# A change to a kernel

A Trainium2 kernel in Tile. Each change is traced through the code before it is run; then its result is given, and at the end why.

## The inputs

From the reference program:

~~~python
kernel_name = 'mk_gps_d2_gnn_r32_2c89e6'
~~~

The reference program's inputs, by name, type and shape:

~~~text
x: float32 [3125, 256]
src: int32 [53125]
dst: int32 [53125]
edge_type_64: int32 [53125]
edge_weight: float32 [53125]
L0_gnn_W: float32 [256, 256]
L0_gnn_b: float32 [256]
L0_mix_W_qkv: float32 [256, 768]
L0_mix_b_qkv: float32 [768]
L0_mix_W_out: float32 [256, 256]
L0_mix_b_out: float32 [256]
L0_ffn_router_w: float32 [32, 256]
L0_ffn_router_b: float32 [32]
L0_ffn_W1: float32 [32, 256, 64]
L0_ffn_b1: float32 [32, 64]
L0_ffn_W2: float32 [32, 64, 256]
L0_ffn_b2: float32 [32, 256]
L1_gnn_query_emb: float32 [256]
L1_gnn_Wq: float32 [256, 256]
L1_gnn_bq: float32 [256]
L1_gnn_Wk: float32 [256, 256]
L1_gnn_bk: float32 [256]
L1_gnn_Wv: float32 [256, 256]
L1_gnn_bv: float32 [256]
L1_gnn_rel_w: float32 [64, 64]
L1_gnn_Wo: float32 [256, 256]
L1_gnn_bo: float32 [256]
L1_gnn_gamma: float32 [256]
L1_gnn_beta: float32 [256]
L1_mix_W_qkv: float32 [256, 384]
L1_mix_W_out: float32 [128, 256]
L1_mix_b_out: float32 [256]
L1_ffn_W_gat: float32 [256, 16]
L1_ffn_att_src: float32 [4, 4]
L1_ffn_att_dst: float32 [4, 4]
L1_ffn_b_gat: float32 [16]
L1_ffn_ln_gamma: float32 [16]
L1_ffn_ln_beta: float32 [16]
L1_ffn_W1: float32 [4, 256, 512]
L1_ffn_b1: float32 [4, 512]
L1_ffn_W2: float32 [4, 512, 256]
L1_ffn_b2: float32 [4, 256]
L1_ffn_edge_index: int32 [2, 32768]
~~~

## The kernel

This version passes the check below. Parts that the changes do not touch are left out, as marked.

~~~python
import math
from contextlib import ExitStack
import numpy as np
import concourse.bacc as bacc
import concourse.bass as bass
import concourse.tile as tile
from concourse import mybir
from concourse.bass_utils import run_bass_kernel_spmd
from concourse.masks import make_identity
F32 = mybir.dt.float32
BF16 = mybir.dt.bfloat16
I32 = mybir.dt.int32
AF = mybir.ActivationFunctionType
OP = mybir.AluOpType
AX = mybir.AxisListType
PSUM = bass.MemoryType.PSUM
DRAM = bass.MemoryType.DRAM
P = 128
N = 3125
D = 256
KB = D // P
NT = 25
NP = NT * P
# ... lines 24 to 26 left out
C = 416
# ... lines 28 to 39 left out
SLOTS = [38, 25, 23, 22, 21, 20, 20, 19, 19, 18, 18, 17, 17, 17, 16, 16, 15, 15, 15, 14, 13, 13, 12, 11, 10]
# ... lines 41 to 47 left out
class Net:
    def __init__(self, ctx, tc, ins, out):
        self.tc, self.nc, self.a, self.out = tc, tc.nc, ins, out
        nc = self.nc
        self.const = const = ctx.enter_context(tc.tile_pool(name="const", bufs=1))
        self.dram = ctx.enter_context(tc.tile_pool(name="dram", bufs=1, space=DRAM))
        self.xs = const.tile([P, NT, D], F32, name="xs")
# ... lines 55 to 61 left out
        self.ident = const.tile([P, P], F32, name="ident")
# ... lines 63 to 71 left out
        self.before = const.tile([P, P], F32, name="before")
        nc.vector.tensor_scalar(self.before, self.iota, self.iotap, None, op0=OP.is_lt)
        self.ones = const.tile([P, P], F32, name="ones")
        nc.vector.memset(self.ones, 1.0)
        self.eps = const.tile([P, 2], F32, name="eps")
# ... lines 77 to 89 left out
    def layernorm(self, work, src, dst, rstd=None):
        nc = self.nc
        st = work.tile([P, 6], F32, name="ln_st")
        mv = work.tile([P, 2], F32, name="ln_mv")
        sd = work.tile([P, 2], F32, name="ln_sd")
# ... lines 95 to 99 left out
    def transpose_to(self, ps, src, dst):
        nc = self.nc
        pT = ps.tile([P, KB, P], F32, name="pT")
        for k in range(KB):
            nc.tensor.transpose(pT[:, k, :], src[:, k * P:(k + 1) * P], self.ident)
        nc.scalar.copy(dst, pT)
    def mm_rows(self, out, xT, w, bias=None):
# ... lines 107 to 145 left out
    def layer0(self):
# ... lines 147 to 150 left out
        with ExitStack() as ctx:
            big = ctx.enter_context(tc.tile_pool(name="l0_big", bufs=1))
            work = ctx.enter_context(tc.tile_pool(name="l0_work", bufs=3))
            xT = big.tile([P, KB, NP], F32, name="xT")
# ... lines 155 to 167 left out
            with tc.tile_pool(name="l0_ps1", bufs=2, space=PSUM) as ps:
                for t in range(NT):
                    xn = work.tile([P, D], F32, name="xn")
# ... lines 171 to 173 left out
                    py = ps.tile([P, D], F32, name="py")
# ... lines 175 to 180 left out
                    pw = ps.tile([P, D], F32, name="py")
# ... lines 182 to 185 left out
                pw = ps.tile([P, D], F32, name="py")
                self.mm_rows(pw[0:1], b_v.unsqueeze(2), w_o, b_o)
                nc.scalar.copy(b_vo, pw[0:1])
            with tc.tile_pool(name="l0_ps2", bufs=1, space=PSUM) as ps, \
# ... lines 190 to 192 left out
                for t in range(NT):
# ... lines 194 to 202 left out
                    st = work.tile([P, 2, 6], F32, name="mx_st")
                    mv = work.tile([P, 2, 2], F32, name="mx_mv")
# ... lines 205 to 208 left out
                    sd = work.tile([P, 3, 2], F32, name="mx_sd")
# ... lines 210 to 230 left out
                kv = big.tile([P, KB, D], F32, name="kv")
# ... lines 232 to 288 left out
                        at = ep.tile([P, D], F32, name="at", bufs=6)
                        nc.sync.dma_start(at, agg[k][t * P:(t + 1) * P, :])
                        nc.vector.tensor_add(self.xs[:, t, :], self.xs[:, t, :], at)
    def experts(self):
# ... lines 293 to 295 left out
        with ExitStack() as ctx:
            big = ctx.enter_context(tc.tile_pool(name="ex_big", bufs=1, reuse_waits="tile"))
            work = ctx.enter_context(tc.tile_pool(name="ex_work", bufs=3, reuse_waits="tile"))
# ... lines 299 to 306 left out
            xT = big.tile([P, KB, NP], F32, name="xT")
            lg = big.tile([P, NT, NE], F32, name="lg")
            oh = big.tile([P, NT, NE], F32, name="oh")
            ohT = big.tile([NE, NP], F32, name="ohT")
# ... lines 311 to 317 left out
            with tc.tile_pool(name="ex_ps1", bufs=2, space=PSUM, reuse_waits="tile") as ps:
                for t in range(NT):
                    xn = work.tile([P, D], F32, name="xn")
# ... lines 321 to 333 left out
                for a0 in range(0, NT, 4):
                    w = min(4, NT - a0)
                    pt = ps.tile([NE, 4, P], F32, name="pt")
# ... lines 337 to 341 left out
            with tc.tile_pool(name="ex_ps2", bufs=3, space=PSUM, reuse_waits="tile") as ps, \
                    tc.tile_pool(name="ex_h", bufs=1, reuse_waits="tile") as hp:
# ... lines 344 to 377 left out
    def segment_max(self, pool, ps, vals, first, dr, dstf, hi, lo, top):
        nc = self.nc
        for g in range(0, CB, 4):
# ... lines 381 to 398 left out
            pt = ps.tile([P, 4, NT, 5], F32, name="sm_pt")
# ... lines 400 to 415 left out
    def look_up(self, pool, ps, table, width, hi, ohr, out, g, n=4):
# ... lines 417 to 424 left out
    def layer1(self):
# ... lines 426 to 430 left out
        with ExitStack() as octx:
            keep = octx.enter_context(tc.tile_pool(name="l1_keep", bufs=1))
# ... lines 433 to 435 left out
            gam = self.load_row(keep, "gam", a["rel_gamma"], P)
# ... lines 437 to 455 left out
                xT = big.tile([P, KB, NP], F32, name="xT")
# ... lines 457 to 520 left out
            sc = keep.tile([P, C, 4], F32, name="sc")
            top = keep.tile([P, NT, 4], F32, name="top")
            nc.vector.memset(top, -BIG)
            with tc.tile_pool(name="l1_edge", bufs=2) as ep, \
                    tc.tile_pool(name="l1_ps3", bufs=2, space=PSUM) as ps:
# ... lines 526 to 594 left out
            with tc.tile_pool(name="l1_out", bufs=3) as work, \
                    tc.tile_pool(name="l1_ps5", bufs=2, space=PSUM) as ps:
                for t in range(NT):
# ... lines 598 to 612 left out
                    uT = work.tile([P, KB, P], F32, name="uT")
# ... lines 614 to 622 left out
    def routed(self):
# ... lines 624 to 627 left out
        with ExitStack() as octx:
            keep = octx.enter_context(tc.tile_pool(name="rt_keep", bufs=1))
            xT = keep.tile([P, KB, NP], F32, name="xT")
# ... lines 631 to 639 left out
            with ExitStack() as ctx:
# ... lines 641 to 657 left out
                with tc.tile_pool(name="rt_ps1", bufs=2, space=PSUM) as ps:
                    for t in range(NT):
                        xn = work.tile([P, D], F32, name="xn")
# ... lines 661 to 806 left out
class Fast(Net):
# ... lines 808 to 821 left out
    def mm_rows(self, out, xT, w, bias=None):
# ... lines 823 to 829 left out
    def prepare(self, ctx):
        tc, nc, a = self.tc, self.nc, self.a
        keep = ctx.enter_context(tc.tile_pool(name="pr_keep", bufs=1, reuse_waits="tile"))
# ... lines 833 to 844 left out
        self.later = keep.tile([3, 2], F32, name="later")
# ... lines 846 to 848 left out
        with ExitStack() as ctx:
            one = ctx.enter_context(tc.tile_pool(name="pr_one", bufs=1, reuse_waits="tile"))
            work = ctx.enter_context(tc.tile_pool(name="pr_work", bufs=4, reuse_waits="tile"))
            ps = ctx.enter_context(tc.tile_pool(name="pr_ps", bufs=1, space=PSUM, reuse_waits="tile"))
# ... lines 853 to 881 left out
            parts = one.tile([P, 5, NT + 1], BF16, name="parts")
# ... lines 883 to 916 left out
            slots = one.tile([P, NT], F32, name="slots")
# ... lines 918 to 935 left out
            for t in range(NT):
                xn = work.tile([P, D], F32, name="xn")
# ... lines 938 to 940 left out
    def ordered(self, one, ps, deg, parts, places=None):
# ... lines 942 to 953 left out
        NQ = 3
# ... lines 955 to 960 left out
        last = one.tile([P, NQ], F32, name="last")
        for q in range(NQ):
            ql = slice(q * Q * NT, (q + 1) * Q * NT)
            pt = ps.tile([P, 512], F32, name="g2a")
            pb = ps.tile([P, 512], F32, name="g2b")
            nc.tensor.matmul(pt[:, :Q * NT], onesb, oh[:, q * Q:(q + 1) * Q, :], start=True, stop=True)
            nc.tensor.matmul(pb[:, :Q * NT], since, oh[:, q * Q:(q + 1) * Q, :], start=True, stop=True)
            nc.vector.tensor_tensor_scan(flat[:, ql], pt[:, :Q * NT], nothing, carry, op0=OP.add, op1=OP.add)
            nc.vector.tensor_copy(last[:, q:q + 1], flat[:, (q + 1) * Q * NT - 1:(q + 1) * Q * NT])
            carry = last[:, q:q + 1]
# ... lines 971 to 975 left out
        rankf = places if places is not None else one.tile([P, 2, NT], F32, name="rankf")
# ... lines 977 to 986 left out
        for g in range(0, NT, G):
# ... lines 988 to 990 left out
            nc.vector.tensor_mul(
                what, hi[:, gs].unsqueeze(2).to_broadcast([P, G, NJ, NT]),
                parts[:, :, gs].rearrange("p j t -> p t j").unsqueeze(3).to_broadcast([P, G, NJ, NT]))
            for t in range(g, g + G):
                nc.tensor.matmul(placed, lo[:, t - g, :], what[:, t - g], start=(t == 0), stop=(t == NT - 1))
        at = one.tile([P, NJ, NT], F32, name="at")
        nc.vector.tensor_copy(at, placed)
        return at
    def sources(self, ctx):
        tc, nc, a = self.tc, self.nc, self.a
        B = 8
# ... lines 1002 to 1008 left out
        one = ctx.enter_context(tc.tile_pool(name="g2_one", bufs=1, reuse_waits="tile"))
        work = ctx.enter_context(tc.tile_pool(name="g2_work", bufs=2, reuse_waits="tile"))
        ps = ctx.enter_context(tc.tile_pool(name="g2_ps", bufs=1, space=PSUM, reuse_waits="tile"))
        dst = one.tile([P, C2], I32, name="dst2")
        slot = one.tile([P, C2], F32, name="slot2")
# ... lines 1014 to 1020 left out
        add = one.tile([P, NT, B + 1], F32, name="add2")
        nc.vector.memset(add, 0.0)
        on = one.tile([P, NT * (B + 1)], F32, name="on2")
        nc.vector.memset(on, 1.0)
        nc.vector.memset(on.rearrange("p (t c) -> p t c", t=NT)[:, :, 0:1], 0.0)
        yield
        for b in range(C2 // B):
# ... lines 1028 to 1030 left out
            part = work.tile([P, 2, B], I32, name="part2")
            nc.vector.tensor_scalar(part[:, 0], dst[:, bl], 7, None, op0=OP.logical_shift_right)
            nc.vector.tensor_scalar(part[:, 1], dst[:, bl], P - 1, None, op0=OP.bitwise_and)
            partf = work.tile([P, 3, B], F32, name="partf2")
            nc.vector.tensor_copy(partf[:, :2], part)
# ... lines 1036 to 1047 left out
            for i in range(0, B, 4):
                pt = ps.tile([P, 4, P], BF16, name="g2a")
                for j in range(4):
                    nc.tensor.transpose(pt[:, j, :], lo[:, i + j, :], self.identb)
                nc.scalar.copy(rw[:, i:i + 4], pt)
# ... lines 1053 to 1069 left out
            yield
# ... lines 1071 to 1074 left out
        nc.vector.tensor_scalar(over, slot, float(GS), None, op0=OP.is_ge)
        nc.vector.scalar_tensor_tensor(slot, dst, float(GS), slot, op0=OP.mult, op1=OP.add)
# ... lines 1077 to 1081 left out
    def source_order(self):
        tc, nc = self.tc, self.nc
        with tc.tile_pool(name="g2_end", bufs=1, reuse_waits="tile") as one,                 tc.tile_pool(name="g2_end_ps", bufs=1, space=PSUM, reuse_waits="tile") as ps:
            parts = one.tile([P, 5, NT], BF16, name="parts2")
            nc.vector.tensor_copy(parts[:, 0], self.iota[:, :NT])
            nc.vector.tensor_copy(parts[:, 1], self.iotap.to_broadcast([P, NT]))
            nc.vector.tensor_copy(parts[:, 2], self.deg2)
            nc.vector.tensor_copy(parts[:, 3:], self.place)
            at = self.ordered(one, ps, self.deg2, parts)
# ... lines 1091 to 1102 left out
    def source_lists(self):
# ... lines 1104 to 1106 left out
        after = mybir.DependencyInfo(mybir.DependencyClass.NoSync, mybir.DependencyReason.DATA)
        done = []
        for c in range(C2):
# ... lines 1110 to 1119 left out
            done.append(ins)
        self.last_scatters = done[-NCH:]
    def neighbours(self):
# ... lines 1123 to 1126 left out
        for t in range(NT):
            if SLOTS2[t]:
# ... lines 1129 to 1133 left out
                for to in self.last_scatters:
                    tc.add_manual_dep(ins.ins, to.name, wait, reason="the last scatters")
                self.nbrs.append(nb)
    def edges_of(self, t):
        nc = self.nc
        S = SLOTS[t]
# ... lines 1140 to 1151 left out
        S2 = S + S % 2
        typ = self.slotted.tile([P, S2], F32, name=f"typ{t}")
# ... lines 1154 to 1156 left out
        nc.vector.tensor_copy(typ, e3[:, 1, :S2])
# ... lines 1158 to 1162 left out
        self.voids.append(void)
        self.srcs.append(src)
        self.typs.append(typ)
        self.wts.append(wt)
    def relations(self, ctx):
        nc, a = self.nc, self.a
        HD, NR = 64, 64
        keep = ctx.enter_context(self.tc.tile_pool(name="rel_keep", bufs=1, side="right", reuse_waits="tile"))
# ... lines 1171 to 1182 left out
    def selectors(self, pool):
        nc = self.nc
        HD = 64
        S = max(SLOTS) + max(SLOTS) % 2
        self.sel = pool.tile([S, S, HD], BF16, name="sel")
        nc.vector.tensor_tensor(self.sel, self.iota[:S, :S].unsqueeze(2).to_broadcast([S, S, HD]),
                                self.iotap[:S].unsqueeze(2).to_broadcast([S, S, HD]), op=OP.is_equal)
        self.mod = pool.tile([P, 1], F32, name="mod")
        nc.vector.tensor_scalar(self.mod, self.iotap, float(HD), -float(HD), op0=OP.is_ge, op1=OP.mult)
        nc.vector.tensor_add(self.mod, self.mod, self.iotap)
# ... lines 1193 to 1199 stand in the diff
        return typT
# ... lines 1201 to 1207 stand in the diff
        ohT = pool.tile([P, 4, P], BF16, name="ohT", bufs=3)
        nc.vector.tensor_scalar(ohT[:, :n // 2], pt[:, :n // 2], self.mod, None, op0=OP.is_equal)
        return ohT
    def relation_rows(self, ps, t, ohT, g):
        nc = self.nc
        HD = 64
        n = min(8, SLOTS[t] + SLOTS[t] % 2 - g)
        pr = ps.tile([P, 8, HD], F32, name="pr", bufs=2)
        for i in range(n // 2):
            for k in range(3):
                nc.tensor.matmul(pr[:, 2 * i:2 * i + 2, :], ohT[:, i, :], self.relb[:, k],
                                 start=(k == 0), stop=(k == 2))
        return pr
    def slots(self, t, ep, eps, w_y):
        nc = self.nc
        S = SLOTS[t]
# ... lines 1224 to 1238 left out
        both = eps.tile([P, 2, D], F32, name="sums", bufs=2)
        for k in range(KB):
            nc.tensor.transpose(both[:, 0, k * P:(k + 1) * P], acc[:, k * P:(k + 1) * P], self.ident)
        nc.scalar.copy(aT, both[:, 0].rearrange("p (k n) -> p k n", k=KB))
        pg = both[:, 1]
        self.mm_rows(pg, aT, w_y)
        nc.vector.tensor_add(self.xs[:, t, :], self.xs[:, t, :], pg)
    def first_mixer(self, ctx, q2T, nq, kvo):
        tc, nc, a = self.tc, self.nc, self.a
        big = ctx.enter_context(tc.tile_pool(name="mx_big", bufs=1, reuse_waits="tile"))
        work = ctx.enter_context(tc.tile_pool(name="mx_work", bufs=3, reuse_waits="tile"))
        ps = ctx.enter_context(tc.tile_pool(name="mx_ps", bufs=1, space=PSUM, reuse_waits="tile"))
# ... lines 1251 to 1261 left out
        for c in range(KB):
            pw = ps.tile([P, D], F32, name="pqv")
            self.mm_rows(pw, w_vT[:, :, c * P:(c + 1) * P], w_o)
            nc.scalar.copy(w_vo[:, c, :], pw)
# ... lines 1266 to 1271 left out
        nc.scalar.copy(b_vo, pw[0:3])
# ... lines 1273 to 1276 left out
        for t in range(NT):
            r = rows(t)
            cols = slice(t * P, (t + 1) * P)
            xn = work.tile([P, D], F32, name="xn")
            self.layernorm(work, self.xs[:, t, :], xn)
            xT = work.tile([P, KB, P], F32, name="xT", bufs=2)
            self.transpose_to(ps, xn, xT)
# ... lines 1284 to 1289 left out
            nc.vector.tensor_add(self.xs[:, t, :], self.xs[:, t, :], pvo)
            st = work.tile([P, 2, 6], F32, name="mx_st")
            mv = work.tile([P, 2, 2], F32, name="mx_mv")
            nc.vector.bn_stats(st[:, 0, :], pq)
            nc.vector.bn_stats(st[:, 1, :], pkv[:, 0:D])
            for k in range(2):
                nc.vector.bn_aggr(mv[:, k, :], st[:, k, :])
            sd = work.tile([P, 3, 2], F32, name="mx_sd")
            nc.scalar.activation(sd[:, 0, :], mv[:, :, 1], AF.Sqrt, bias=self.eps[:, 1:2],
                                 scale=float(D))
            nc.vector.reciprocal(sd[:, 1, :], sd[:, 0, :])
            nc.vector.scalar_tensor_tensor(sd[:, 2, :], mv[:, :, 0], -1.0, sd[:, 1, :],
# ... lines 1302 to 1306 left out
            nc.scalar.activation(q2, pq, AF.Square, bias=sd[:, 2, 0:1], scale=sd[:, 1, 0:1])
            nc.scalar.activation(k2, pkv[:, 0:D], AF.Square, bias=sd[:, 2, 1:2],
                                 scale=sd[:, 1, 1:2])
            nc.scalar.copy(v, pkv[:, D:])
# ... lines 1311 to 1317 left out
        kv = big.tile([P, KB, D], F32, name="kv")
# ... lines 1319 to 1323 left out
        nc.scalar.activation(cn, csum, AF.Sqrt)
        nc.vector.tensor_scalar_max(cn, cn, 1e-12)
        nc.vector.reciprocal(cn, cn)
# ... lines 1327 to 1336 left out
        nc.scalar.activation(nq, nq, AF.Sqrt)
        nc.vector.tensor_scalar_max(nq, nq, 1e-12)
        nc.vector.reciprocal(nq, nq)
        nc.vector.tensor_scalar(nq, nq, 1.0 / math.sqrt(N), None, op0=OP.mult)
    def front(self, q2T, qT, kvtab, own):
# ... lines 1342 to 1344 left out
        with ExitStack() as ctx:
            big = ctx.enter_context(tc.tile_pool(name="l0_big", bufs=1, reuse_waits="tile"))
            ep = ctx.enter_context(tc.tile_pool(name="l0_edge", bufs=2, reuse_waits="tile"))
            eps = ctx.enter_context(tc.tile_pool(name="l0_eps", bufs=1, space=PSUM, reuse_waits="tile"))
# ... lines 1349 to 1352 left out
            for t in range(NT):
                nc.gpsimd.indirect_dma_start(
                    out=self.xs[:, t, :], out_offset=None, in_=a["x"],
                    in_offset=bass.IndirectOffsetOnAxis(ap=self.pidx[:, t:t + 1], axis=0))
            counted = self.sources(ctx)
            next(counted)
            with ExitStack() as mctx:
                self.first_mixer(mctx, q2T, nq, kvo)
            fb = ctx.enter_context(tc.tile_pool(name="ff_big", bufs=1, reuse_waits="tile"))
            fw = ctx.enter_context(tc.tile_pool(name="ff_work", bufs=2, reuse_waits="tile"))
            ps = ctx.enter_context(tc.tile_pool(name="ff_ps", bufs=1, space=PSUM, reuse_waits="tile"))
# ... lines 1364 to 1389 left out
            for w, n, n1, name in ((w_kv, 2 * D, 2 * D, "rel_bkv"), (w_qm, D, D + P, "rel_bq")):
# ... lines 1391 to 1399 left out
                biases.append(self.terms(fb, name, row))
            b_kv, b_qm = biases
            def chosen(ts, xT):
# ... lines 1403 to 1405 left out
                for j, t in enumerate(ts):
# ... lines 1407 to 1409 left out
                    nc.vector.scalar_tensor_tensor(self.xs[:, t, :], po, nq[:, t:t + 1],
                                                   self.xs[:, t, :], op0=OP.mult, op1=OP.add)
                    xn = fw.tile([P, D], F32, name="xn")
                    self.layernorm(fw, self.xs[:, t, :], xn)
                    self.transpose_to(ps, xn, xT[:, :, cols])
                    pl = ps.tile([P, NE], F32, name="pT")
# ... lines 1416 to 1424 left out
                ohT = fw.tile([NE, 512], F32, name="ohT", bufs=1)
                offT = fw.tile([NE, 512], BF16, name="offT", bufs=1)
                pt = ps.tile([NE, 4, P], F32, name="pT")
                for j in range(w):
                    nc.tensor.transpose(pt[:, j, :], oh[:, j, :], self.ident)
                nc.scalar.copy(ohT[:, :w * P].rearrange("e (j p) -> e j p", p=P), pt[:, :w, :])
                nc.vector.tensor_scalar(offT[:, :w * P], ohT[:, :w * P], -1.0, None, op0=OP.add)
                return ohT, offT
            def experts(ts, xT, ohT, offT):
                w = len(ts)
                n = w * P
                pos = [ps.tile([P, 2, D], F32, name="po", bufs=2) for _ in range((w + 1) // 2)]
                for j in range(w):
                    nc.tensor.matmul(pos[j // 2][:, j % 2], ohT[:, j * P:(j + 1) * P], b2,
                                     start=(j % 2 == 0), stop=False)
                for m in range(M):
# ... lines 1441 to 1446 left out
                    nc.scalar.activation(h[:, :n], ph[:, :n], AF.Relu, bias=b1[:, m:m + 1])
# ... lines 1448 to 1450 left out
                for j, t in enumerate(ts):
                    nc.vector.scalar_tensor_tensor(self.xs[:, t, :], pos[j // 2][:, j % 2], 0.0,
                                                   self.xs[:, t, :], op0=OP.max, op1=OP.add)
# ... lines 1454 to 1457 left out
            def projections(ts):
                n0, n = ts[0] * P, len(ts) * P
                xT = fw.tile([P, KB, 512], F32, name="xT")
                vm = fw.tile([P, 4, P], F32, name="vm", bufs=1)
                for j, t in enumerate(ts):
                    xq = fw.tile([P, 2 * D], F32, name="xq")
                    self.layernorm(fw, self.xs[:, t, :], xq[:, D:])
                    cols = slice(j * P, (j + 1) * P)
                    self.transpose_to(ps, xq[:, D:], xT[:, :, cols])
# ... lines 1467 to 1470 left out
                    kv = fw.tile([P, 2 * D], F32, name="kv")
                    nc.scalar.copy(kv[:, :D], pkv[:, :D])
                    nc.vector.tensor_copy(kv[:, D:], pkv[:, D:])
                    nc.scalar.activation(xq[:, :D], pqm[:, 0:D], AF.Copy, scale=64 ** -0.5)
                    nc.vector.tensor_copy(vm[:, j, :], pqm[:, D:])
                    self.stored.append(nc.gpsimd.indirect_dma_start(
                        out=kvtab[:, :], in_=kv, in_offset=None,
                        out_offset=bass.IndirectOffsetOnAxis(ap=self.pid[:, t:t + 1], axis=0)).ins)
                    nc.sync.dma_start(own[t * P:(t + 1) * P, :], xq)
# ... lines 1480 to 1482 left out
                nc.scalar.copy(qT[:, n0:n0 + n], pk[:, :n])
# ... lines 1484 to 1494 left out
                nc.scalar.activation(ek[:, :r], pk[:, :r], AF.Exp, bias=m[:, 0:1], accum_out=m[:, 1:2])
                pe = ps.tile([P, 4, P], F32, name="pT")
                ekT = fw.tile([P, 4, P], F32, name="h", bufs=3)
                for j in range(len(ts)):
                    nc.tensor.transpose(pe[:rows(ts[j]), j, :], ek[:, j * P:j * P + rows(ts[j])], self.ident)
                if ts[-1] == NT - 1:
                    nc.scalar.copy(ekT[:LAST, 0], pe[:LAST, 0])
                else:
                    nc.scalar.copy(ekT, pe)
                pc = ps.tile([P, P], F32, name="ph")
                for j, t in enumerate(ts):
# ... lines 1506 to 1515 left out
            for t0 in range(0, NT, 4):
                ts = range(t0, min(t0 + 4, NT))
                for t in ts:
                    self.slots(t, ep, eps, w_y)
                    for _ in range(2):
                        next(counted, None)
                xT = fw.tile([P, KB, 512], F32, name="xT")
                ohT, offT = chosen(ts, xT)
                experts(ts, xT, ohT, offT)
                projections(ts)
    def layers(self):
# ... lines 1527 to 1531 left out
        with ExitStack() as octx:
            self.slotted = octx.enter_context(tc.tile_pool(name="slotted", bufs=1, reuse_waits="tile"))
            mix = octx.enter_context(tc.tile_pool(name="l1_mix", bufs=1, side="right", reuse_waits="tile"))
# ... lines 1535 to 1543 left out
            with ExitStack() as mctx:
                one = mctx.enter_context(tc.tile_pool(name="l1_q2", bufs=1, side="right", reuse_waits="tile"))
# ... lines 1546 to 1549 left out
                with tc.tile_pool(name="l1_ctx", bufs=1, side="right", reuse_waits="tile") as cp, \
                        tc.tile_pool(name="l1_ps2", bufs=1, space=PSUM, reuse_waits="tile") as ps:
# ... lines 1552 to 1557 left out
                    nc.vector.reciprocal(den, self.den1)
                    pc = ps.tile([P, P], F32, name="pk")
                    nc.tensor.transpose(pc, ctx, self.ident)
                    ctxT = cp.tile([P, P], F32, name="ctxT")
                    nc.vector.tensor_copy(ctxT, pc)
                    pcw = ps.tile([P, D], F32, name="pk")
                    nc.tensor.matmul(pcw, ctxT, w_mo, start=True, stop=True)
                    nc.vector.tensor_scalar(cw, pcw, den, None, op0=OP.mult)
            keep = octx.enter_context(tc.tile_pool(name="l1_keep", bufs=1, reuse_waits="tile"))
            w_o = self.load_kb(keep, "w_o", a["rel_wo"])
# ... lines 1568 to 1587 stand in the diff
                            rr = self.relation_rows(ps, t, ohT, g)
                            if g + 8 < S:
                                ohT = self.relation_one_hots(ep, ps, t, typT, g + 8)
                        r0 = g % 8
                        kv = ep.tile([P, 4, 2 * D], F32, name="kv", bufs=14)
                        groups.append((g, n, kv))
                        for j in range(n):
                            nc.gpsimd.indirect_dma_start(
                                out=kv[:, j, :], out_offset=None, in_=kvtab[:, :],
                                in_offset=bass.IndirectOffsetOnAxis(ap=self.srcs[t][:, g + j:g + j + 1],
                                                                    axis=0))
                        k = kv[:, :n, :D]
                        k4 = k.rearrange("p j (h d) -> p j h d", d=HD)
                        nc.vector.tensor_tensor(
# ... lines 1602 to 1607 stand in the diff
                    m = ep.tile([P, 2, 4], F32, name="m")
                    nc.vector.tensor_reduce(m[:, 0, :], s4, axis=AX.X, op=OP.max)
# ... lines 1610 to 1622 stand in the diff
                            v = kv[:, j, D:]
                            if j == 3 and g % 8 == 0:
                                v4 = v.rearrange("p (h d) -> p h d", d=HD)
                                nc.vector.tensor_mul(v4, v4, sc[:, s, :].unsqueeze(2).to_broadcast([P, 4, HD]))
                            else:
                                for h in range(4):
# ... lines 1629 to 1649 stand in the diff
                    nc.scalar.dma_start(att[:, j, :], row_bcast(a[n], P))
                self.htab = self.dram.tile([NP + 1, 20], F32, name="htab")
                none = keep.tile([1, 20], F32, name="none")
# ... lines 1653 to 1680 stand in the diff
                    for i, t in enumerate(ts):
                        ins = nc.gpsimd.indirect_dma_start(
                            out=self.htab[:NP, :], in_=hx[:, i, :], in_offset=None,
                            out_offset=bass.IndirectOffsetOnAxis(ap=self.pid[:, t:t + 1], axis=0)).ins
# ... lines 1685 to 1725 stand in the diff
        with tc.If(bad < 1) as cmp:
            self.routed_by_slots()
        with cmp.Else():
            for t in range(NT):
                nc.gpsimd.indirect_dma_start(
                    out=self.xtab[:, :], in_=self.xs[:, t, :], in_offset=None,
                    out_offset=bass.IndirectOffsetOnAxis(ap=self.pid[:, t:t + 1], axis=0))
            for t0 in range(0, NT, 5):
                nc.sync.dma_start(self.xs[:, t0:t0 + 5, :],
# ... lines 1735 to 1737 left out
    def finish(self):
        pass
    def routed_by_slots(self):
# ... lines 1741 to 1744 left out
        free = [t for t in range(NT) if not SLOTS2[t]]
        busy = [t for t in range(NT) if SLOTS2[t]]
        with ExitStack() as ctx:
            keep = ctx.enter_context(tc.tile_pool(name="rt_keep", bufs=1, reuse_waits="tile"))
            work = ctx.enter_context(tc.tile_pool(name="rt_work", bufs=3, reuse_waits="tile"))
            ps = ctx.enter_context(tc.tile_pool(name="rt_ps", bufs=1, space=PSUM, reuse_waits="tile"))
            ctx.enter_context(tc.manual_schedule(
                engines={mybir.EngineType.Activation, mybir.EngineType.DVE}))
            hx = keep.tile([P, NT, 24], F32, name="hx")
            for t in free + busy:
# ... lines 1755 to 1769 left out
            for j, n in enumerate(("gat_asrc", "gat_adst", "gat_b", "gat_gamma", "gat_beta")):
# ... lines 1771 to 1781 left out
            def neighbours(t):
                S = SLOTS2[t]
# ... lines 1784 to 1789 left out
            def attend(t, ed, agg):
                S = SLOTS2[t]
# ... lines 1792 to 1808 left out
            def gates(ts, agg):
# ... lines 1810 to 1817 left out
                nc.vector.reciprocal(den, den)
# ... lines 1819 to 1829 left out
                nc.scalar.activation(s[:, :, 2], s[:, :, 1], AF.Sqrt, bias=self.eps[:, 0:1], scale=1.0 / 16)
                nc.vector.reciprocal(s[:, :, 3], s[:, :, 2])
# ... lines 1832 to 1851 left out
                nc.vector.reciprocal(s[:, :, 4], s[:, :, 4])
# ... lines 1853 to 1859 left out
                for i, t in enumerate(ts):
# ... lines 1861 to 1863 left out
            order = free + busy
            steps = []
            now = 1.25 * NT + 4
            for i in range(0, len(free), 5):
                steps.append((now, free[i:i + 5], None))
            for i in range(0, len(busy), 4):
                for t in busy[i:i + 4]:
                    now += 1.25 * SLOTS2[t]
                    steps.append((now, busy[i:i + 4], t))
# ... lines 1873 to 1877 left out
            def step():
                _, ts, t = steps.pop(0)
                if t is None:
# ... lines 1881 to 1888 left out
            def hidden(ts, xT, e):
                w = len(ts) * P
                h = work.tile([P, M, 512], F32, name="h")
                for m in range(M):
# ... lines 1893 to 1896 left out
                    nc.scalar.activation(h[:, m, :w], ph[:, :w], AF.Gelu, bias=b1[:, e, m:m + 1])
                return h
            def outs(ts, hs, e0):
                for j, t in enumerate(ts):
# ... lines 1901 to 1906 left out
                    if t < NF:
                        nc.scalar.copy(f[:, t, e0:e0 + 2, :], po)
                        continue
                    if steps or len(done) == 0:
                        while steps:
                            step()
                        nc.vector.tensor_copy(gate, placed)
                        done.append(True)
# ... lines 1915 to 1918 left out
                    for _ in range(2):
                        if late:
                            kept(late.pop(0))
            def add(t, e, val):
                nc.vector.scalar_tensor_tensor(self.xs[:, t, :], val, gate[:, t, e:e + 1], self.xs[:, t, :],
                                               op0=OP.mult, op1=OP.add)
            def put(t):
                r = rows(t)
                ins = nc.gpsimd.indirect_dma_start(
                    out=self.out[:, :], in_=self.xs[:r, t, :], in_offset=None,
# ... lines 1929 to 1932 left out
                puts.append(t)
# ... lines 1934 to 1945 left out
            last = None
            for t0 in range(0, NT, 4):
                ts = range(t0, min(t0 + 4, NT))
                w = len(ts)
                xT = work.tile([P, 4, KB, P], F32, name="xT", bufs=2)
                nc.sync.dma_start(xT[:, :w], self.normed[t0:t0 + w].rearrange("t p k n -> p t k n"))
                for e0 in (0, 2):
                    hs = []
                    for e in (e0, e0 + 1):
                        while steps and steps[0][0] + 8 < clock:
                            step()
                        hs.append(hidden(ts, xT, e))
                        clock += 2.4 * w
                        if e == e0 and last:
                            outs(*last)
                            last = None
                    clock += 4.6 * w
                    last = ts, hs, e0
            outs(*last)
            while late:
# ... lines 1966 to 2016 left out
def run(net):
    with net.tc.tile_pool(name="lists", bufs=1, reuse_waits="tile") as net.lists:
# ... lines 2019 to 2043 left out
~~~

## The check

Each version is built for the chip and then run in the instruction-level simulator with its race detector on. The run must end, and the outputs must be finite and agree with the reference within bounds. A version can fail by a data race, a semaphore race, a deadlock, NaN or inf, wrong values, a read of memory that it has not written, or a refusal by the build. The simulator fills memory that was never written with NaN and refuses most reads of bytes that still belong to an earlier tile. Tile gives a tile its slot at its first write; tiles of one tag take their slots in the order in which the code first writes them, while other ready work may be reordered; a deadlock over slots is found when the kernel is built.

## Change 1, to the kernel above

~~~diff
--- before.py
+++ after.py
@@ -1193,7 +1193,7 @@
     def types_by_slot(self, pool, ps, t):
         nc = self.nc
         S2 = SLOTS[t] + SLOTS[t] % 2
-        pt = ps.tile([S2, P], F32, name="pT")
+        pt = ps.tile([S2, P], F32, name="pS")
         nc.tensor.transpose(pt, self.typs[t], self.ident)
         typT = pool.tile([S2, P], BF16, name="typT")
         nc.vector.tensor_copy(typT, pt)
@@ -1201,7 +1201,7 @@
     def relation_one_hots(self, pool, ps, t, typT, g):
         nc = self.nc
         n = min(8, SLOTS[t] + SLOTS[t] % 2 - g)
-        pt = ps.tile([P, 4, P], F32, name="pT")
+        pt = ps.tile([P, 4, P], F32, name="pS")
         for i in range(n // 2):
             nc.tensor.matmul(pt[:, i], self.sel[:typT.shape[0], g + 2 * i:g + 2 * i + 2, :].rearrange("s i r -> s (i r)"),
                              typT, start=True, stop=True)
@@ -1568,20 +1568,22 @@
             b_o = self.load_terms(keep, keep, "b_o", a["rel_bo"])
             gam = self.load_row(keep, "gam", a["rel_gamma"], P)
             S0 = max(SLOTS)
-            with tc.tile_pool(name="l1_edge", bufs=2, reuse_waits="tile") as ep, \
-                    tc.tile_pool(name="l1_ps3", bufs=1, space=PSUM, reuse_waits="tile") as ps:
+            with ExitStack() as ctx3:
+                ep = ctx3.enter_context(tc.tile_pool(name="l1_edge", bufs=2, reuse_waits="tile"))
+                ps = ctx3.enter_context(tc.tile_pool(name="l1_ps3", bufs=1, space=PSUM, reuse_waits="tile"))
                 self.selectors(keep)
-                def ready(t):
-                    xq = ep.tile([P, 2 * D], F32, name="xq", bufs=3)
+                qs = ps.tile([P, 2, D], F32, name="q")
+                def ready(t, out):
+                    xq = ep.tile([P, 2 * D], F32, name="xq", bufs=4)
                     nc.sync.dma_start(xq, own[t * P:(t + 1) * P, :])
-                    q = ps.tile([P, D], F32, name="q", bufs=2)
-                    nc.scalar.copy(q, xq[:, :D])
+                    yield
+                    nc.scalar.copy(qs[:, t % 2], xq[:, :D])
                     typT = self.types_by_slot(ep, ps, t)
-                    return xq, q, typT, self.relation_one_hots(ep, ps, t, typT, 0)
-                def scores(t, xq, q, typT, ohT):
+                    yield
+                    out.extend((xq, typT, self.relation_one_hots(ep, ps, t, typT, 0)))
+                def scores(t, xq, typT, ohT, sc, groups):
                     S = SLOTS[t]
-                    sc = ep.tile([P, S0, 4], F32, name="sc", bufs=3)
-                    groups = []
+                    q = qs[:, t % 2]
                     for g in range(0, S, 4):
                         n = min(4, S - g)
                         if g % 8 == 0:
@@ -1602,6 +1604,7 @@
                             k4, k4, rr[:, r0:r0 + n].unsqueeze(2).to_broadcast([P, n, 4, HD]), op=OP.add)
                         nc.vector.tensor_mul(k, k, q[:, None, :].to_broadcast([P, n, D]))
                         nc.vector.tensor_reduce(sc[:, g:g + n, :], k4, axis=AX.X, op=OP.add)
+                        yield
                     s4 = sc[:, :S].rearrange("p s h -> p h s")
                     nc.vector.tensor_tensor(s4, s4, self.voids[t][:, None, :].to_broadcast([P, 4, S]),
                                             op=OP.add)
@@ -1610,13 +1613,12 @@
                     nc.vector.tensor_tensor(sc[:, :S], sc[:, :S], m[:, 0:1, :].to_broadcast([P, S, 4]),
                                             op=OP.subtract)
                     nc.scalar.activation(sc[:, :S], sc[:, :S], AF.Exp)
+                    yield
                     nc.vector.tensor_reduce(m[:, 0, :], s4, axis=AX.X, op=OP.add)
                     nc.vector.reciprocal(m[:, 1, :], m[:, 0, :])
                     nc.vector.tensor_tensor(sc[:, :S], sc[:, :S], m[:, 1:2, :].to_broadcast([P, S, 4]),
                                             op=OP.mult)
-                    return sc, groups
-                def values(t, xq, sc, groups):
-                    pu = ps.tile([P, D], F32, name="pu", bufs=2)
+                def values(t, sc, groups, pu):
                     for g, n, kv in groups:
                         for j in range(n):
                             s = g + j
@@ -1629,21 +1631,27 @@
                                     nc.scalar.activation(v[:, h * HD:(h + 1) * HD], v[:, h * HD:(h + 1) * HD],
                                                          AF.Copy, scale=sc[:, s, h:h + 1])
                             nc.tensor.matmul(pu, self.ident, v, start=(s == 0), stop=(s == SLOTS[t] - 1))
-                    return pu
+                        yield
                 def project(t, xq, pu, z, mv):
                     u = ep.tile([P, D], F32, name="u")
                     nc.scalar.copy(u, pu)
+                    pT = ps.tile([P, KB, P], F32, name="pT")
+                    for k in range(KB):
+                        nc.tensor.transpose(pT[:, k, :], u[:, k * P:(k + 1) * P], self.ident)
+                    yield
                     uT = ep.tile([P, KB, P], F32, name="uT")
-                    self.transpose_to(ps, u, uT)
+                    nc.scalar.copy(uT, pT)
                     pz = ps.tile([P, 2, D], F32, name="pz")
                     self.mm_rows(pz[:, 0], uT, w_o, b_o)
                     nc.tensor.matmul(pz[:, 1], qT[:, t * P:(t + 1) * P], cw, start=True, stop=False)
                     nc.tensor.matmul(pz[:, 1], self.ones3, b_mo, start=False, stop=True)
+                    yield
                     nc.vector.tensor_add(z, xq[:, D:], pz[:, 0])
                     nc.vector.tensor_add(self.xs[:, t, :], self.xs[:, t, :], pz[:, 1])
                     st = ep.tile([P, 6], F32, name="ln_st")
                     nc.vector.bn_stats(st, z)
                     nc.vector.bn_aggr(mv, st)
+                    yield
                 w_g = self.load_kb(keep, "w_g", a["gat_w"])
                 att = keep.tile([P, 2, 16], F32, name="att")
                 for j, n in enumerate(("gat_asrc", "gat_adst")):
@@ -1653,28 +1661,46 @@
                 nc.vector.memset(none, 0.0)
                 nc.vector.memset(none[:, 16:], -BIG)
                 nc.scalar.dma_start(self.htab[NP:NP + 1, :], none)
-                def router_rows(ts):
+                def norms(ts, z, mv):
                     n, t0 = len(ts), ts[0]
+                    sd = ep.tile([P, 2, 5], F32, name="ln_sd")
+                    nc.scalar.activation(sd[:, 0, :n], mv[:, :n, 1], AF.Sqrt, bias=self.eps[:, 0:1])
+                    yield True
+                    nc.vector.reciprocal(sd[:, 1, :n], sd[:, 0, :n])
                     st = ep.tile([P, 5, 6], F32, name="rr_st")
-                    mv = ep.tile([P, 5, 2], F32, name="rr_mv")
-                    sd = ep.tile([P, 2, 5], F32, name="rr_sd")
+                    mv2 = ep.tile([P, 5, 2], F32, name="rr_mv")
+                    sd2 = ep.tile([P, 2, 5], F32, name="rr_sd")
                     for i, t in enumerate(ts):
+                        nc.vector.scalar_tensor_tensor(z[:, i, :], z[:, i, :], mv[:, i, 0:1], gam,
+                                                       op0=OP.subtract, op1=OP.mult)
+                        nc.vector.scalar_tensor_tensor(self.xs[:, t, :], z[:, i, :], sd[:, 1, i:i + 1],
+                                                       self.xs[:, t, :], op0=OP.mult, op1=OP.add)
                         nc.vector.bn_stats(st[:, i, :], self.xs[:, t, :])
-                        nc.vector.bn_aggr(mv[:, i, :], st[:, i, :])
-                    nc.scalar.activation(sd[:, 0, :n], mv[:, :n, 1], AF.Sqrt, bias=self.eps[:, 0:1])
-                    nc.vector.reciprocal(sd[:, 1, :n], sd[:, 0, :n])
+                        nc.vector.bn_aggr(mv2[:, i, :], st[:, i, :])
+                        if i % 2:
+                            yield True
+                    nc.scalar.activation(sd2[:, 0, :n], mv2[:, :n, 1], AF.Sqrt, bias=self.eps[:, 0:1])
+                    yield True
+                    nc.vector.reciprocal(sd2[:, 1, :n], sd2[:, 0, :n])
                     hx = ep.tile([P, 5, 20], F32, name="hx")
                     tmp = ep.tile([P, 5, 16], F32, name="rr_tmp")
                     for i, t in enumerate(ts):
                         xn = ep.tile([P, D], F32, name="xn")
-                        nc.vector.tensor_scalar(xn, self.xs[:, t, :], mv[:, i, 0:1], sd[:, 1, i:i + 1],
+                        nc.vector.tensor_scalar(xn, self.xs[:, t, :], mv2[:, i, 0:1], sd2[:, 1, i:i + 1],
                                                 op0=OP.subtract, op1=OP.mult)
+                        yield True
+                        pT = ps.tile([P, KB, P], F32, name="pT")
+                        for k in range(KB):
+                            nc.tensor.transpose(pT[:, k, :], xn[:, k * P:(k + 1) * P], self.ident)
+                        yield
                         xT = ep.tile([P, KB, P], F32, name="uT")
-                        self.transpose_to(ps, xn, xT)
+                        nc.scalar.copy(xT, pT)
                         ph = ps.tile([P, 16], F32, name="pz")
                         self.mm_rows(ph, xT, w_g)
                         nc.sync.dma_start(self.normed[t], xT)
+                        yield
                         nc.scalar.copy(hx[:, i, :16], ph)
+                    yield True
                     nc.vector.tensor_mul(tmp[:, :n], hx[:, :n, :16], att[:, 0:1, :].to_broadcast([P, n, 16]))
                     nc.vector.tensor_reduce(hx[:, :n, 16:], tmp[:, :n].rearrange("p t (h e) -> p t h e", e=4),
                                             axis=AX.X, op=OP.add)
@@ -1685,41 +1711,72 @@
                         if t:
                             tc.declare_no_dep(ins, group="htab", reason="other nodes")
                         tc.add_to_no_dep_group("htab", ins)
-                def norms(ts, z, mv):
-                    n = len(ts)
-                    sd = ep.tile([P, 2, 5], F32, name="ln_sd")
-                    nc.scalar.activation(sd[:, 0, :n], mv[:, :n, 1], AF.Sqrt, bias=self.eps[:, 0:1])
-                    nc.vector.reciprocal(sd[:, 1, :n], sd[:, 0, :n])
-                    for i, t in enumerate(ts):
-                        nc.vector.scalar_tensor_tensor(z[:, i, :], z[:, i, :], mv[:, i, 0:1], gam,
-                                                       op0=OP.subtract, op1=OP.mult)
-                        nc.vector.scalar_tensor_tensor(self.xs[:, t, :], z[:, i, :], sd[:, 1, i:i + 1],
-                                                       self.xs[:, t, :], op0=OP.mult, op1=OP.add)
-                last = None
-                z = mv = None
+                    yield
                 parts = [range(a0, b0) for a0, b0 in zip((0, 5, 10, 15, 20, 23), (5, 10, 15, 20, 23, 25))]
-                this = ready(0)
-                for t in range(NT + 1):
-                    now = None
+                todo = [], []
+                free = [True]
+                def behind(n):
+                    while n and (todo[0] or todo[1]):
+                        q = todo[0] if todo[0] and free[0] else todo[1]
+                        r = next(q[0], todo)
+                        if q is todo[1]:
+                            free[0] = r is not None
+                        if r is todo:
+                            q.pop(0)
+                        else:
+                            n -= 1
+                def projected(t, xq, pu):
+                    part = next(p for p in parts if t in p)
+                    i = t - part[0]
+                    if i == 0:
+                        made[:] = [ep.tile([P, 5, D], F32, name="z"), ep.tile([P, 5, 2], F32, name="ln_mv")]
+                    z, mv = made
+                    todo[0].append(project(t, xq, pu, z[:, i, :], mv[:, i, :]))
+                    if t == part[-1]:
+                        todo[1].append(norms(part, z, mv))
+                made = []
+                ctx3.enter_context(tc.manual_schedule(
+                    engines={mybir.EngineType.Activation, mybir.EngineType.DVE}))
+                this = []
+                for _ in ready(0, this):
+                    pass
+                vals = None
+                for t in range(NT):
                     if t == 4:
                         self.neighbours()
-                    if t < NT:
-                        xq = this[0]
-                        sc, groups = scores(t, *this)
-                        if t + 1 < NT:
-                            this = ready(t + 1)
-                        now = t, xq, values(t, xq, sc, groups)
-                    if last:
-                        part = next(p for p in parts if last[0] in p)
-                        i = last[0] - part[0]
-                        if i == 0:
-                            z = ep.tile([P, 5, D], F32, name="z")
-                            mv = ep.tile([P, 5, 2], F32, name="ln_mv")
-                        project(last[0], last[1], last[2], z[:, i, :], mv[:, i, :])
-                        if last[0] == part[-1]:
-                            norms(part, z, mv)
-                            router_rows(part)
-                    last = now
+                    sc = ep.tile([P, S0, 4], F32, name="sc", bufs=3)
+                    groups = []
+                    n = -(-SLOTS[t] // 4)
+                    later = []
+                    soon = ready(t + 1, later) if t + 1 < NT else iter(())
+                    steps = scores(t, *this, sc, groups)
+                    left = 0 if vals is None else len(vals[2])
+                    for i in range(n):
+                        next(steps)
+                        if i == 0 and vals is not None:
+                            for _ in vals[5]:
+                                pass
+                        for _ in range(-(-left // (n - i))):
+                            next(vals[4])
+                            left -= 1
+                        if i >= 1:
+                            next(soon, None)
+                        behind(2)
+                    for _ in soon:
+                        pass
+                    next(steps)
+                    if vals is not None:
+                        projected(vals[0], vals[1], vals[3])
+                    pu = ps.tile([P, D], F32, name="pu", bufs=2)
+                    vals = t, this[0], groups, pu, values(t, sc, groups, pu), steps
+                    this = later
+                behind(2)
+                for _ in vals[5]:
+                    pass
+                for _ in vals[4]:
+                    behind(1)
+                projected(vals[0], vals[1], vals[3])
+                behind(-1)
     def routed(self):
         tc, nc, a = self.tc, self.nc, self.a
         bad = nc.values_load(self.flag2, min_val=0, max_val=P)
~~~

### Trace

1. The hunks in order.
- `types_by_slot` and `relation_one_hots`: PSUM tag `pT` becomes `pS`.
- The pools move to `ctx3`. The per-tile `q` (two slots) becomes one tile `qs` [P,2,D] indexed by `t % 2`. `xq` goes from 3 to 4 slots. `ready` becomes a generator that fills a list.
- `scores`: a yield after each group and one after Exp; `sc` and `groups` come from the caller.
- `values`: a yield per group; `pu` comes from the caller.
- `project`: three yields, with `transpose_to` written out.
- `router_rows` is merged into `norms`; statistics are renamed `mv2`, `sd2`; yields of `True` or nothing.
- The driver: `behind`, `projected`, `todo`, `free`, and a manual schedule for Activation and DVE.

2. PSUM banks. Before: pT 1, q 2, pr 2, pu 2, pz 1 = 8. After: pS 1, q 1 (2·256·4 = 2048 bytes, one bank), pr 2, pT 1, pz 1, pu 2 = 8. The eight banks are exactly used. SBUF grows by one `xq`, 2 KiB; the total cannot be formed from the printed lines.

3. `qs`. ScalarE writes half `(t+1) % 2` while VectorE may read half `t % 2` of the same bank. The Trainium skill's PSUM page says two engines in one bank and quadrant collide even on disjoint columns. Is the pair ordered? It is one tile, and Tile serializes same-bank accesses of two engines within a tensor, so semaphores are placed. Could the half be overwritten too early? `ready(t+1)` runs in trip t and overwrites the half of t-1, whose last `tensor_mul` by `q` was in the group loop of trip t-1. It comes later in program order, and the tracked dependency carries it.

4. Generator counts. `scores` yields ceil(S/4) times, then once after Exp.
- Trip 0: S=38, n=10; ten `next(steps)`, and the eleventh runs mask, max and Exp.
- Trip 1: n=7, left=10; the first `next(steps)` issues group 0, then `vals[5]` is drained (sum, reciprocal, multiply of trip 0) before any `next(vals[4])`. Values therefore use finished weights. Quotas are 2,2,2,1,1,1,1 = 10.
- Trip 24: n=3, left=3 gives 1,1,1.
- Tail: `vals[5]` is drained, then `vals[4]`.

`later` is filled at latest by `for _ in soon`. At n=3 the loop makes two calls and the rest follows. `*this` gives xq, typT, ohT, matching the signature. At t=24 `this[0]` is read before `this = later`.

5. ACT and DVE now run in program order. Can an allocation wait for a release that stands later in program order? Each tag needs its live count.
- `kv`, 14 slots: trip 1 begins with 10+1 = 11, then two groups are consumed per new one in the first three steps and one after that. Maximum 11.
- `sc`, 3: trip t writes sc(t) while sc(t-1) is live; sc(t-2) ended in trip t-1.
- `m`, 2: m(t-1) finishes at i=0 of trip t, before m(t) is written.
- `typT`, 2: t and t+1.
- `ohT`, 3: for S=38 the order is X8, X16, R (the next tile's), X24, X32. X24 needs X8, used at i=2; X32 needs X16, used at i=4. The next trip's X8 needs a free slot, and R is used by `relation_rows` just before it. These close.
- `pS`, 1: written by TensorE and read by VectorE inside one step, never held across a yield.
- `pr`, 2: one serves two groups.

6. Does `behind` keep up for `xq` and `pu`? Project(t-2) is queued at the end of trip t-1 and needs three steps in trip t. Trip t offers 2n steps, at least 6 (n=3). A non-free `norms` can delay it by at most two steps (after the transposes, after `mm_rows`), so 5 ≤ 6. `xq(t+2)` is loaded in trip t+1 with t-1, t and t+1 live: four. xq(t-2) was last read by the `tensor_add` of project's third step in trip t. `pu(t)` is first written in trip t+1 and copied by project(t) in trip t+2; `pu(t+2)` starts in trip t+3. Two slots suffice. In the tail, pu(24) needs pu(22), whose copy was in trip 24.

7. `pT` and `pz` with one slot each. Could a project start between a `norms` write of `pT` and its read? After the transposes `norms` yields None, so `free[0]` is False and `todo[1]` is chosen again. After `mm_rows` into `ph` it yields None again; `scalar.copy(hx...)` then precedes the next `yield True`. In the reverse direction, a project in `todo[0]` with free True is always chosen until it ends. After the last bare yield of `norms`, the next call returns `todo`, which is not None, so free becomes True and the entry is popped. No state leaves `todo[0]` full, free False and `todo[1]` empty. `behind(-1)` ends when both are empty.

8. Does `norms(part)` start before the part's last project? Both are appended together. When an older `norms` ends, free is True, so `todo[0]` goes first. A newer `norms` therefore starts only with `todo[0]` drained, and `mv` is complete.

9. `z` and `ln_mv`, two slots. A norms of five takes 1+2+1+15+1+1 = 21 steps.
- Part 0 is queued after trip 5; trips 6, 7, 8 leave 7 each, so it ends in 8. Part 2's z is first written in trip 12.
- Part 1 ends in trip 13; part 3's z starts in trip 17.
- Part 2 is queued after trip 15; trips 16 to 19 leave 5 each, so it ends in 20. Part 4 starts in 22.
- Part 3 is queued after trip 20, and its z use is over within its first steps in trip 21. Part 5 starts after trip 24.

The rr tags and `hx` are used by one norms at a time. `uT`, `u` and `xn` have two slots and short uses; the DMA of `normed` from `xT` only delays a release.

10. Values. `z` is normalized with `mv` and `sd`; `xs` statistics go to `mv2`, `sd2`, which `tensor_scalar` reads. The order xs+pz, xs+z·sd, `bn_stats` is unchanged per tile. For n=3 and n=2 the slices `:n` match rows written. Operands: `tensor_add` takes one PSUM input, and scalars are SBUF columns. `pu` accumulates alone in its bank, with start at s==0 and stop at the last slot, across interleaved matmuls to other banks.

11. `self.neighbours()` still stands at t==4; its allocation lines are left out. The manual schedule covers only ACT and DVE, and a context of the same form is used in `routed_by_slots`. It is entered last and left first.

12. Weighing: no count exceeds its slots, and every one-slot PSUM tag is written and read without an intruder. The riskiest new access is the ScalarE write of `qs[:, t % 2]` beside VectorE reads of the same bank, closed by `qs` being a single tile whose bank accesses Tile orders. The next is `pT` shared by two generators, closed by `free[0] = r is not None`. The remaining doubt lies in the unprinted SBUF total and in the manual schedule. The forecast is a pass.

Verdict before the run: it passes the check (chance of passing: 84 in 100).

### Result

The version passed the check. It also gave the right result on a Trainium2 chip.

## Why change 1 passed

A near version deadlocked:

~~~text
DeadlockException: Deadlock detected!
Tile xq_15827 (needed by I-15828, InstDMACopy from kernel.py::1578) is waiting for a slot of tag 'xq' (without tag= or offset=, a tile's tag is its name) of pool 'l1_edge' (bufs=4); all of that tag's slots are held by xq_14944, xq_15137, xq_15358, xq_15592.
Tile kv_16301 (needed by I-16304, InstDMACopy from kernel.py::1597) is waiting for a slot of tag 'kv' (without tag= or offset=, a tile's tag is its name) of pool 'l1_edge' (bufs=14); all of that tag's slots are held by kv_15507, kv_15556, kv_15619, kv_15669, kv_15743, kv_15791, kv_15849, kv_15909, kv_15983, kv_16032, kv_16090, kv_16136, kv_16199, kv_16248.
[cut]
~~~

From that version to this one:

~~~diff
--- before.py
+++ after.py
@@ -1666,5 +1666,5 @@
                     sd = ep.tile([P, 2, 5], F32, name="ln_sd")
                     nc.scalar.activation(sd[:, 0, :n], mv[:, :n, 1], AF.Sqrt, bias=self.eps[:, 0:1])
-                    yield
+                    yield True
                     nc.vector.reciprocal(sd[:, 1, :n], sd[:, 0, :n])
                     st = ep.tile([P, 5, 6], F32, name="rr_st")
@@ -1679,7 +1679,7 @@
                         nc.vector.bn_aggr(mv2[:, i, :], st[:, i, :])
                         if i % 2:
-                            yield
+                            yield True
                     nc.scalar.activation(sd2[:, 0, :n], mv2[:, :n, 1], AF.Sqrt, bias=self.eps[:, 0:1])
-                    yield
+                    yield True
                     nc.vector.reciprocal(sd2[:, 1, :n], sd2[:, 0, :n])
                     hx = ep.tile([P, 5, 20], F32, name="hx")
@@ -1689,4 +1689,5 @@
                         nc.vector.tensor_scalar(xn, self.xs[:, t, :], mv2[:, i, 0:1], sd2[:, 1, i:i + 1],
                                                 op0=OP.subtract, op1=OP.mult)
+                        yield True
                         pT = ps.tile([P, KB, P], F32, name="pT")
                         for k in range(KB):
@@ -1700,5 +1701,5 @@
                         yield
                         nc.scalar.copy(hx[:, i, :16], ph)
-                    yield
+                    yield True
                     nc.vector.tensor_mul(tmp[:, :n], hx[:, :n, :16], att[:, 0:1, :].to_broadcast([P, n, 16]))
                     nc.vector.tensor_reduce(hx[:, :n, 16:], tmp[:, :n].rearrange("p t (h e) -> p t h e", e=4),
@@ -1713,9 +1714,14 @@
                     yield
                 parts = [range(a0, b0) for a0, b0 in zip((0, 5, 10, 15, 20, 23), (5, 10, 15, 20, 23, 25))]
-                todo = []
+                todo = [], []
+                free = [True]
                 def behind(n):
-                    while todo and n:
-                        if next(todo[0], todo) is todo:
-                            todo.pop(0)
+                    while n and (todo[0] or todo[1]):
+                        q = todo[0] if todo[0] and free[0] else todo[1]
+                        r = next(q[0], todo)
+                        if q is todo[1]:
+                            free[0] = r is not None
+                        if r is todo:
+                            q.pop(0)
                         else:
                             n -= 1
@@ -1726,7 +1732,7 @@
                         made[:] = [ep.tile([P, 5, D], F32, name="z"), ep.tile([P, 5, 2], F32, name="ln_mv")]
                     z, mv = made
-                    todo.append(project(t, xq, pu, z[:, i, :], mv[:, i, :]))
+                    todo[0].append(project(t, xq, pu, z[:, i, :], mv[:, i, :]))
                     if t == part[-1]:
-                        todo.append(norms(part, z, mv))
+                        todo[1].append(norms(part, z, mv))
                 made = []
                 ctx3.enter_context(tc.manual_schedule(
@@ -1756,5 +1762,5 @@
                         if i >= 1:
                             next(soon, None)
-                        behind(2 if len(todo) > 1 else 1)
+                        behind(2)
                     for _ in soon:
                         pass
~~~

ACT and DVE keep code order under `manual_schedule`, so with four `xq` slots the ACT copies that project(t-4)'s last read waits for must stand before the `qs` copy that waits for xq(t). The passing version ensures this: `q = todo[0] if todo[0] and free[0] else todo[1]` serves projections first, and `yield True` marks where `norms` may be interrupted. Each trip offers 2n steps, at least 6; a projection needs 3 plus at most 2 of delay.

The near version kept one FIFO, so a queued `norms` ran whole before later projections. A norms of five had 16 steps there. By recount, part 2's is queued after trip 15 and gets 3 steps in trip 16 (`behind` drops to one step once it is alone in the queue) and 8 in trip 17, leaving 5. In trip 18, xq(15) to xq(18) hold all four slots. The first two groups run four of those 5 steps, so project(15) has not started before `nc.scalar.copy(qs[:, t % 2], xq[:, :D])` for tile 19. Its `u` and `uT` copies stand behind that copy on ACT, and its read of `xq[:, D:]` follows, so the slot never frees.

The message prints this: `xq_15827` waits, four tiles hold the slots. The full `kv` tag is likely the gathers running ahead of stalled compute. Tile indices are not printed, so mapping the ids to tiles 15 to 19 is likely. The rule comes from the code and the message's slot counts.

The trace in hindsight. The forecast was right. Step 6 decided it: three projection steps, at most two of `norms` delay, at least six offered, and four live `xq` tiles. Step 7 supplied the `free[0]` argument. Recounting slots, banks (8 before, 8 after), the 21-step norms and the z trips, the pass settles the open SBUF total of step 2, and that `self.neighbours()` in step 11, whose allocation lines are left out, does no harm. The chip's right result supports the shared `qs` bank on hardware.

To carry over. When hand-interleaved generators run under a manual schedule, count for each tag, in the trips with fewest steps, whether the last access to the oldest tile, and what it waits for, stand on each ordered engine before the first instruction there that waits for the tile that needs its slot, with the longest queued job in front.
